# A change to a kernel

A Trainium2 kernel in raw Bass. Each change is traced through the code before it is run; then its result is given, and at the end why.

## The inputs

From the reference program:

~~~python
kernel_name = 'mk_macaron_d1_jaxref_r8_aeec90'
_drawn_inputs = setup_inputs
def setup_inputs(seed: int=0):
    np.random.seed(seed)
    _w = jnp.asarray
    def _L0_attn_setup():
        import jax, jax.numpy as jnp
        import numpy as np
        B, L, D, P = (4, 512, 128, 32)
        EPS = 1e-08
        def _feature_map(x):
            return jax.nn.elu(x) + 1.0
        key = jax.random.key(seed)
        kx, kq, kk, kv, kp = jax.random.split(key, 5)
        x = jax.random.normal(kx, (B, L, D), dtype=jnp.float32)
        scale = 1.0 / np.sqrt(D)
        Wq = jax.random.uniform(kq, (D, D), jnp.float32, -scale, scale)
        Wk = jax.random.uniform(kk, (D, D), jnp.float32, -scale, scale)
        Wv = jax.random.uniform(kv, (D, D), jnp.float32, -scale, scale)
        g = jax.random.normal(kp, (D, P), dtype=jnp.float32)
        proj, _ = jnp.linalg.qr(g, mode='reduced')
        return {'x': x, 'Wq': Wq, 'Wk': Wk, 'Wv': Wv, 'proj': proj}
    _L0_attn_in = _L0_attn_setup()
    def _L0_ffn_setup():
        import jax, jax.numpy as jnp
        import numpy as np
        D_MODEL = 128
        D_FF = 512
        N_EXPERTS = 4
        key = jax.random.key(seed)
        ks = jax.random.split(key, 8)
        s_in = 1.0 / np.sqrt(D_MODEL)
        s_ff = 1.0 / np.sqrt(D_FF)
        x = jax.random.normal(ks[0], (4, 256, D_MODEL), dtype=jnp.float32)
        W1 = jax.random.uniform(ks[1], (N_EXPERTS, D_MODEL, D_FF), jnp.float32, -s_in, s_in)
        b1 = jax.random.uniform(ks[2], (N_EXPERTS, D_FF), jnp.float32, -s_in, s_in)
        W2 = jax.random.uniform(ks[3], (N_EXPERTS, D_FF, D_MODEL), jnp.float32, -s_ff, s_ff)
        b2 = jax.random.uniform(ks[4], (N_EXPERTS, D_MODEL), jnp.float32, -s_ff, s_ff)
        Wg = jax.random.uniform(ks[5], (D_MODEL, N_EXPERTS), jnp.float32, -s_in, s_in)
        bg = jax.random.uniform(ks[6], (N_EXPERTS,), jnp.float32, -s_in, s_in)
        return {'x': x, 'W1': W1, 'b1': b1, 'W2': W2, 'b2': b2, 'Wg': Wg, 'bg': bg}
    _L0_ffn_in = _L0_ffn_setup()
    _d = {'L0_attn_x': _L0_attn_in['x'], 'L0_attn_Wq': _L0_attn_in['Wq'], 'L0_attn_Wk': _L0_attn_in['Wk'], 'L0_attn_Wv': _L0_attn_in['Wv'], 'L0_attn_proj': _L0_attn_in['proj'], 'L0_ffn_W1': _L0_ffn_in['W1'], 'L0_ffn_b1': _L0_ffn_in['b1'], 'L0_ffn_W2': _L0_ffn_in['W2'], 'L0_ffn_b2': _L0_ffn_in['b2'], 'L0_ffn_Wg': _L0_ffn_in['Wg'], 'L0_ffn_bg': _L0_ffn_in['bg']}
    _x0 = _d['L0_attn_x']
    _d['L0_attn_x'] = jax.random.normal(jax.random.fold_in(jax.random.key(seed), 1), (2, 2048, 128), dtype=_x0.dtype)
    del _x0
    return _d
def setup_inputs(seed=0):
    import zlib
    import numpy as np
    out = dict(_drawn_inputs(seed))
    spreads = {}
    factors = {}
    for name, (base, spread) in spreads.items():
        noise = np.random.default_rng([zlib.crc32(name.encode()), seed]).standard_normal(out[name].shape)
        drawn = base * np.exp(spread * noise) if base else spread * noise
        out[name] = jnp.asarray(drawn.astype(out[name].dtype))
    for name, factor in factors.items():
        out[name] = (out[name] * factor).astype(out[name].dtype)
    return out
~~~

## The kernel

This version passes the check below. Parts that the changes do not touch are left out, as marked.

~~~python
import concourse.bass as bass
from concourse import mybir
from contextlib import ExitStack
import itertools
class Stage:
    def __init__(self, sem):
        self.sem = sem
    def done(self, instruction):
        instruction.then_inc(self.sem, 1)
def need(eng, stage, j):
    if j >= 0:
        eng.wait_ge(stage.sem, j + 1)
class Chain:
    def __init__(self, eng, sem):
        self.eng, self.sem, self.n = eng, sem, 0
    def did(self, instruction, wait=True):
# ... lines 17 to 20 left out
def build(nc, x, wq, wk, wv, proj, w1, b1, w2, b2, wg, bg, out):
    f32, bf16, i32 = mybir.dt.float32, mybir.dt.bfloat16, mybir.dt.int32
    ALU, ACT, AX = mybir.AluOpType, mybir.ActivationFunctionType, mybir.AxisListType
    P = 128
    B, L, D = x.shape
    NE, _, F = w1.shape
    R = proj.shape[1]
    NC = F // P
    T = L // P
    V = T + NE - 1
    GS = 4
    NG = T // GS
    SW = F + NC + D
    WG = 96
# ... lines 35 to 37 left out
    BANK = 512
# ... lines 39 to 41 left out
    assert D == P and B == 2 and T % GS == 0 and GS * R == P and NE * T <= 256
# ... lines 43 to 48 left out
    with ExitStack() as ctx:
        def sb(name, shape, dt=f32):
            return ctx.enter_context(nc.sbuf_tensor(name, shape, dt))
        def several(name, shape, n, dt=f32):
            return [sb(f"{name}{i}", shape, dt) for i in range(n)]
        def sem(name):
            return ctx.enter_context(nc.semaphore(name))
# ... lines 56 to 66 left out
        Pr = sb("Pr", [P, R])
# ... lines 68 to 85 left out
        blocks = sb("blocks", [P, GS])
        same = sb("same", [P, P])
# ... lines 88 to 93 left out
        G0 = several("G0_", [P, T * RW], B)
        G1 = several("G1_", [P, T * RW], B)
        xn = several("xn", [P, D], NXN)
        hT_in = several("hT_in", [P, T * P], 2)
        slab = several("slab", [P, SW], NSLAB)
        hT = several("hT", [P, F], NHT)
        ST1 = several("ST1_", [P, T, 6], B)
        MV1 = several("MV1_", [P, T, 2], B)
        VE1 = several("VE1_", [P, T], B)
        RS1 = several("RS1_", [P, T], B)
        VE2 = several("VE2_", [P, T], B)
        xTs = several("xTs", [P, GS * P], 2)
        KQ = several("KQ", [P, 2, T * R], B)
# ... lines 107 to 113 stand in the diff
        QT = sb("QT", [P, NG * P])
        DEN = sb("DEN", [P, T])
        DENE = sb("DENE", [P, T])
        Z = sb("Z", [P, T])
        lgm, lg, eq, pref, wh, wh3 = (sb(n, [P, NE, T]) for n in ("lgm", "lg", "eq", "pref", "wh", "wh3"))
        top, first, pos = (sb(n, [P, T]) for n in ("top", "first", "pos"))
        hot = sb("hot", [P, NE, T], bf16)
        cum = sb("cum", [P, NE * T])
        pos_i, tile_i, slot_i = (sb(n, [P, T], i32) for n in ("pos_i", "tile_i", "slot_i"))
        nslot, one = sb("nslot", [P, T]), sb("one", [P, 1])
        away = sb("away", [P, GS, P], bf16)
        A1 = sb("A1", [P, T, T], bf16)
        AV = sb("AV", [P, T, 2, T], bf16)
# ... lines 127 to 139 left out
        S1, S2 = several_psum(ctx, nc, "S", 2, BANK, f32)
# ... lines 141 to 153 left out
        ffn = stages("ffn", "norm xT xTs up hT down res out")
        sd = stages("sd", "xT xTs mm")
        la = stages("la", "ve rstd kq exp kr z part parts gt gts kv kvs qT qTs")
        lb = stages("lb", "num x2 ve rstd")
        block = ctx.enter_context(nc.Block(no_gpsimd_drain=True))
        def ph_of(f, b):
            return 2 * f + b
        def g_rows(f, b):
            return (G0, G1)[f][b]
        def row(f, b, t, lo=0, n=D):
            return g_rows(f, b)[:, t * RW + lo:t * RW + lo + n]
        def cols(b, lo, n, c):
            return G0[b][:, :].rearrange("p (t c) -> p t c", c=RW)[:, lo:lo + n, c]
# ... lines 167 to 173 stand in the diff
        def group(ph, j):
            return ph * len(GROUPS) + j
        def group_of_tile(k):
            ph, t = divmod(k, T)
            return group(ph, max(j for j, (first, _) in enumerate(GROUPS) if first <= t))
        def norms_of(ph, v):
            def at(p):
                return NORM_EARLY if p in (1, 2) else NORM_LATE
            return ([(ph, t) for t in range(T) if at(ph)[t] == v and (ph, v) != (0, 0)] +
                    [(ph + 1, t) for t in range(T) if ph + 1 < 2 * B and at(ph + 1)[t] + V == v])
        def tau(ph, t):
            return ph * T + t
        def full(s):
            return V <= s < 3 * V and 4 <= s % V < 12
# ... lines 188 to 193 left out
        def need_hots(eng, r, g):
            if g < hots_of(r):
                need(eng, rt["sl"], sum(hots_of(i) for i in range(r)) + g)
            else:
                need(eng, rt["sla"], far_hots(r, g))
        def chunk_ahead(s, lead):
            ph, v = divmod(s + lead, V)
            return (ph, v) if ph < 2 * B and v % CHUNK == 0 else None
        def loaded(eng, table, ph, lo, unit):
            f, b = divmod(ph, 2)
            _, values = nc.values_load_multi_w_load_instructions(
                table[f][b][0:1, lo:lo + CHUNK], engines=[eng.engine], min_val=0, max_val=(NE - 1) * unit,
                skip_runtime_bounds_check_because="DVE keeps experts within 0..NE-1 and tiles within 0..T-1")
# ... lines 207 to 220 stand in the diff
            H = T // 2
            w1_v = W1[:, :].rearrange("p (e k) -> p e k", e=NE)
            w2_v = W2[:, :].rearrange("p (c e d) -> p e c d", e=NE, d=D)
            def load_x(b, i):
                n = T // XN[b]
                eng.dma_start(X0[b][:, i * n:(i + 1) * n, :], x_b[b][:, i * n:(i + 1) * n, :]).then_inc(s_x[b][i], 16)
            def load_w2(e):
                eng.dma_start(w2_v[:, e, :, :], w2[e, :, :].rearrange("(c p) d -> p c d", p=P)).then_inc(s_w["w2"], 16)
            def store_x(b, h):
                for i in range(h * XN[b] // 2, (h + 1) * XN[b] // 2):
                    eng.wait_ge(s_x[b][i], 16)
                eng.dma_start(rows0_v[b][:, h * H:(h + 1) * H, 0:D], X0[b][:, h * H:(h + 1) * H, :]).then_inc(s_rows0[b], 16)
            def store_stats(b, h):
# ... lines 234 to 240 left out
            eng.dma_start(w1_v[:, :, F + NC:SW], b2.unsqueeze(0).to_broadcast([P, NE, D])).then_inc(s_w["b2"], 16)
# ... lines 242 to 254 left out
            def copy_slab(s):
                ph, v = divmod(s, V)
                if v % CHUNK == (s == 1):
                    need(eng, rt["visit"], ph)
                    v -= v % CHUNK
                    offs.update({ph * V + v + i: e for i, e in enumerate(loaded(eng, v_slab, ph, v, SW))})
# ... lines 261 to 272 left out
            for s in range(2 * B * V):
                ph, v = divmod(s, V)
                if s + SLAB_LEAD < 2 * B * V:
# ... lines 276 to 283 left out
        def _(eng):
# ... lines 285 to 289 left out
            eng.memset(blocks[:, :], 1.0).then_inc(s_const, 1)
# ... lines 291 to 296 left out
            eng.affine_select(out=blocks[:, :], in_=blocks[:, :], compare_op=ALU.is_ge, fill=0.0, base=0,
                              pattern=[[-R, GS]], channel_multiplier=1).then_inc(s_const, 1)
# ... lines 299 to 303 left out
            eng.affine_select(out=blocks[:, :], in_=blocks[:, :], compare_op=ALU.is_ge, fill=0.0, base=R - 1,
                              pattern=[[R, GS]], channel_multiplier=-1).then_inc(s_const, 1)
# ... lines 306 to 309 left out
            for i in range(GS):
                eng.wait_ge(s_same, i + 1)
                eng.affine_select(out=same[:, :].rearrange("p (c r) -> p c r", r=R),
                                  in_=same[:, :].rearrange("p (c r) -> p c r", r=R), compare_op=ALU.not_equal, fill=1.0,
                                  base=-i * R, pattern=[[0, GS], [-1, R]], channel_multiplier=1).then_inc(s_same, 1)
# ... lines 315 to 318 left out
            def pow_la(b, g):
                lo, hi = g * GS, (g + 1) * GS
                need(eng, la["ve"], b * NG + g)
                la["rstd"].done(eng.tensor_tensor(RS1[b][:, lo:hi], VE1[b][:, lo:hi], neghalf[:, lo:hi], ALU.pow))
            def pow_lb(b, g):
                lo, hi = g * GS, (g + 1) * GS
                need(eng, lb["ve"], b * NG + g)
                lb["rstd"].done(eng.tensor_tensor(cols(b, lo, GS, D + 1), VE2[b][:, lo:hi], neghalf[:, lo:hi], ALU.pow))
            issued = Stage(s_issued)
            count = itertools.count()
            def rested(columns):
                k = next(count)
                need(eng, issued, k - 1)
                if k:
                    eng.memset(rest[:, 0:columns], 0.0)
            def gather(f, b, t, second=False, columns=4 * P):
                if second:
                    next(count)
                else:
                    rested(columns)
                if t == 0:
                    need(eng, rt["src"], ph_of(f, b))
                    if f == 0:
                        eng.wait_ge(s_rows0[b], 64)
                    else:
                        eng.wait_ge(s_rows1[b], 16 * NG)
                eng.indirect_dma_start(out=row(f, b, t, 0, RW), out_offset=None, in_=(rows0, rows1)[f][b],
                                       in_offset=bass.IndirectOffsetOnAxis(ap=src[f][b][:, t:t + 1], axis=0),
                                       engine_sem=issued.sem)\
                   .then_inc(s_gather[b][t], 16)
            def scatter(b, t, second=False, columns=4 * P):
                if second:
                    next(count)
                else:
                    rested(columns)
                need(eng, ffn["out"], ph_of(1, b) * V + t + NE - 1)
                index = G1[b][:, t * RW + D + 2:t * RW + D + 3].bitcast(i32)
                eng.indirect_dma_start(out=out_rows, out_offset=bass.IndirectOffsetOnAxis(ap=index, axis=0),
                                       in_=row(1, b, t), in_offset=None, engine_sem=issued.sem).then_inc(s_scatter, 16)
            def begun(s):
                need(eng, ffn["out"], s - 1)
            def midway(s):
                need(eng, ffn["up"], min(s + UP_LEAD, 2 * B * V - 1))
            def attention_pow(ph, v):
# ... lines 363 to 370 stand in the diff
                need(eng, rt["a1"], r)
                need(eng, rt["inv"], r - 1)
                eng.tensor_tensor(AV[:, :, 1, :], A1[:, :, :], lane_f[:, 0:T].unsqueeze(2).to_broadcast([P, T, T]), ALU.mult)\
                   .then_inc(s_av, 1)
            def gather_first(f, b, s, k):
                gather(f, b, 3 * k // 2)
                if k % 2:
# ... lines 378 to 386 stand in the diff
            for t in range(EARLY0):
                gather(0, 0, t)
            for v in range(V):
                s = v
                begun(s)
                if v in (1, 2):
                    pow_front(1, v - 1)
                if v + EARLY0 < T:
                    gather(0, 0, v + EARLY0, second=v in (1, 2))
                if v == HOT0 + 2:
                    place_tiles(1)
                if v >= FIRST0:
                    gather(0, 1, v - FIRST0)
# ... lines 400 to 419 stand in the diff
                attention_pow(2, v)
                for t in SCATTERS.get(v, ()):
                    scatter(0, t)
                if v == HOT1 + 1:
                    place_tiles(3)
# ... lines 425 to 437 stand in the diff
            chain = Chain(eng, s_dve)
            did = chain.did
            eng.wait_ge(s_const, 17)
            eng.memset(ones_b[:, :], 1.0).then_inc(s_constd, 1)
            eng.memset(zeros[:, :], 0.0).then_inc(s_constd, 1)
            eng.memset(Wkq[:, 2 * R + NE:WG], 0.0).then_inc(s_constd, 1)
            eng.tensor_copy(below_b[:, :], below[:, :]).then_inc(s_constd, 1)
            eng.tensor_copy(lane_b[:, :], lane_i[:, :]).then_inc(s_constd, 1)
            eng.tensor_copy(lane_f[:, :], lane_i[:, 0:VW]).then_inc(s_constd, 1)
            eng.tensor_copy(part1[:, :], part_i[:, :]).then_inc(s_constd, 1)
            eng.tensor_copy(exp_no[:, :, :], exp_no_i[:, :, :]).then_inc(s_constd, 1)
            eng.tensor_copy(q0[:, :], q0_i[:, :]).then_inc(s_constd, 1)
            eng.memset(one[:, :], 1.0).then_inc(s_constd, 1)
# ... lines 451 to 456 left out
            def front_variance(b, h):
                lo, hi = h * T // 2, (h + 1) * T // 2
                S = ST0[b]
                did(eng.tensor_tensor(rb_[:, lo:hi], S[:, lo:hi, 1], S[:, lo:hi, 4], ALU.subtract), False)
                did(eng.tensor_tensor(rc[:, lo:hi], S[:, lo:hi, 2], S[:, lo:hi, 5], ALU.add), False)
                did(eng.tensor_tensor(ra[:, lo:hi], S[:, lo:hi, 1], S[:, lo:hi, 4], ALU.add))
                did(eng.tensor_tensor(rd[:, lo:hi], rb_[:, lo:hi], rb_[:, lo:hi], ALU.mult), False)
                did(eng.tensor_scalar(MR0[b][:, lo:hi, 0], ra[:, lo:hi], 0.5, None, ALU.mult), False)
                did(eng.tensor_scalar(re[:, lo:hi], rc[:, lo:hi], 1.0 / D, EPS_LN, ALU.mult, ALU.add))
                ln0["ve"].done(eng.scalar_tensor_tensor(out=VE0[b][:, lo:hi], in0=rd[:, lo:hi], scalar=0.25,
                                                        in1=re[:, lo:hi], op0=ALU.mult, op1=ALU.add))
            def split_b2(step):
# ... lines 469 to 475 left out
                if step == 3:
                    did(eng.tensor_tensor(B2l[:, :], B2f[:, :], B2m[:, :], ALU.subtract), False)
                    did(eng.tensor_scalar(B2h[:, :], B2h[:, :], ident[0:3, 0:1], None, ALU.mult))
                if step == 4:
                    did(eng.scalar_tensor_tensor(out=B2m[:, :], in0=B2m[:, :], scalar=ident[0:3, 1:2], in1=B2h[:, :],
                                                 op0=ALU.mult, op1=ALU.add))
                if step == 5:
                    eng.scalar_tensor_tensor(out=B2s[0:3, :], in0=B2l[:, :], scalar=ident[0:3, 2:3], in1=B2m[:, :],
                                             op0=ALU.mult, op1=ALU.add).then_inc(s_foldd, 1)
# ... lines 485 to 487 left out
            def center_qkv():
                eng.wait_ge(s_w["w3"], 48)
                did(eng.tensor_reduce(W3m[:, :], W3[:, :, :], AX.X, ALU.add))
                eng.scalar_tensor_tensor(out=W3[:, :, :], in0=W3m[:, :].unsqueeze(2).to_broadcast([P, 3, D]),
                                         scalar=-1.0 / D, in1=W3[:, :, :], op0=ALU.mult, op1=ALU.add)\
                   .then_inc(s_foldd, 1)
            def folded():
                eng.wait_ge(s_fold, 2)
                eng.tensor_copy(Wkq[:, 0:2 * R], TR[:, 0:2 * R]).then_inc(s_foldd, 1)
# ... lines 497 to 499 left out
                eng.tensor_copy(Wkq[:, 2 * R:2 * R + NE], Wg[:, 0:NE]).then_inc(s_foldd, 1)
            def te(a):
                return a[:, :, :].rearrange("p e t -> p t e")
            def over_e(a):
                return a[:, :].unsqueeze(1).to_broadcast([P, NE, T])
            def route_hot(f, b):
                ph = ph_of(f, b)
                if f == 0:
                    need(eng, fr["mm"], b * NG + NG - 1)
                    need(eng, ln0["rstd"], 2 * b + 1)
                    logits, rstd = S1[:, 0:NE * T].rearrange("p (t e) -> p e t", e=NE), MR0[b][:, :, 1]
# ... lines 511 to 517 left out
                rt["lgm"].done(eng.tensor_tensor(lgm[:, :, :], logits, rstd.unsqueeze(1).to_broadcast([P, NE, T]), ALU.mult))
                need(eng, rt["lgm"], ph)
                did(eng.tensor_tensor(lg[:, :, :], lgm[:, :, :], Bg[:, :].unsqueeze(2).to_broadcast([P, NE, T]), ALU.add))
                did(eng.tensor_reduce(top[:, :], te(lg), AX.X, ALU.max))
                did(eng.tensor_tensor(eq[:, :, :], lg[:, :, :], over_e(top), ALU.is_ge))
                did(eng.scalar_tensor_tensor(out=pref[:, :, :], in0=eq[:, :, :], scalar=-8.0, in1=exp_no[:, :, :],
                                             op0=ALU.mult, op1=ALU.add))
                did(eng.tensor_reduce(first[:, :], te(pref), AX.X, ALU.min))
                rt["hot"].done(eng.tensor_tensor(hot[:, :, :], pref[:, :, :], over_e(first), ALU.is_equal))
            def route_slots(f, b):
# ... lines 528 to 534 left out
                did(eng.tensor_tensor(wh3[:, :, :], wh[:, :, :], hot[:, :, :], ALU.mult), False)
# ... lines 536 to 541 left out
                rt["neg"].done(eng.tensor_scalar(nslot[:, :], slot_i[:, :], -1.0, None, ALU.mult))
                eng.wait_ge(s_av, 2 * ph)
                rt["a1"].done(eng.tensor_tensor(A1[:, :, :], tile_i[:, :].unsqueeze(2).to_broadcast([P, T, T]),
                                                lane_f[:, 0:T].unsqueeze(1).to_broadcast([P, T, T]), ALU.is_equal))
            def route_hots(r):
                for c in range(0, hots_of(r) * GS, GS):
                    rt["sl"].done(eng.tensor_tensor(SL[:, c:c + GS, :],
                                                    slot_i[:, c:c + GS].unsqueeze(2).to_broadcast([P, GS, P]),
                                                    lane_b[:, :].unsqueeze(1).to_broadcast([P, GS, P]), ALU.is_equal))
            def visit_tables(f, b):
# ... lines 552 to 555 left out
                did(eng.tensor_tensor(ge[:, :, :], lane_f[:, :].unsqueeze(1).to_broadcast(over_v),
                                      vis[:, :].unsqueeze(2).to_broadcast(over_v), ALU.is_ge))
                did(eng.tensor_reduce(exf[:, :], ge[:, :, :].rearrange("p e v -> p v e"), AX.X, ALU.add))
                did(eng.scalar_tensor_tensor(out=qv[:, :], in0=exf[:, :], scalar=-float(P), in1=q0[:, :], op0=ALU.mult,
                                             op1=ALU.add), False)
                for table, unit in ((v_slab, SW), (v_exp, D)):
                    did(eng.tensor_scalar(table[f][b][:, :], exf[:, :], float(unit), None, ALU.mult), False)
                rt["visit"].done(eng.tensor_scalar(v_row[f][b][:, :], exf[:, :], float(RW), None, ALU.mult))
            def visit_masks(f, b):
# ... lines 565 to 567 left out
                did(eng.tensor_tensor(ge2[:, :, :], qv[:, :].unsqueeze(1).to_broadcast(over_v),
                                      ends.unsqueeze(2).to_broadcast(over_v), ALU.is_ge))
                did(eng.tensor_reduce(own[:, :], ge2[:, :, :].rearrange("p e v -> p v e"), AX.X, ALU.add))
                did(eng.tensor_tensor(own[:, :], own[:, :], exf[:, :], ALU.is_equal))
                did(eng.tensor_scalar(mask[f][b][:, :], own[:, :], 0.5, None, ALU.mult))
            def route_src(f, b):
                ph = ph_of(f, b)
                need(eng, rt["inv"], ph)
                rt["tab"].done(eng.tensor_copy(tab[:, :, :], S2[:, 0:2 * T].rearrange("p (c t) -> p c t", t=T)))
                need(eng, rt["tab"], ph)
                did(eng.scalar_tensor_tensor(out=tok[:, :], in0=tab[:, 0, :], scalar=float(T), in1=tab[:, 1, :],
                                             op0=ALU.mult, op1=ALU.add))
                rt["src"].done(eng.tensor_scalar(src[f][b][:, :], tok[:, :], -float(T), None, ALU.add))
            at = {}
            def load_rows(ph, v):
                f, b = divmod(ph, 2)
                at.update({ph * V + v + i: (v + i) * RW - e for i, e in enumerate(loaded(eng, v_row, ph, v, RW))})
            def norm(ph, t):
# ... lines 586 to 590 left out
                ffn["norm"].done(eng.tensor_scalar(xn[k % NXN][:, :], row(f, b, t), row(f, b, t, D, 1), row(f, b, t, D + 1, 1),
                                                   ALU.subtract, ALU.mult))
            def residual(s):
                ph, v = divmod(s, V)
# ... lines 595 to 600 left out
                r = g_rows(f, b)[:, bass.ds(at[s], D)]
                ffn["res"].done(eng.scalar_tensor_tensor(out=r, in0=slab[s % NSLAB][:, F + NC:SW],
                                                         scalar=mask[f][b][:, v:v + 1], in1=r, op0=ALU.mult, op1=ALU.add))
            def finish(s):
                ph, v = divmod(s, V)
                f, b = divmod(ph, 2)
                need(eng, ffn["down"], s)
                if s + RES_LEAD <= 2 * B * V and not full(s + RES_LEAD - 1):
# ... lines 609 to 611 left out
                r = g_rows(f, b)[:, bass.ds(at[s], D)]
                ffn["out"].done(eng.scalar_tensor_tensor(out=r, in0=DN[s % 2][:, 0:D], scalar=mask[f][b][:, v:v + 1],
                                                         in1=r, op0=ALU.mult, op1=ALU.add))
            def la_stat(b, t):
                need(eng, ffn["out"], b * V + t + NE - 1)
                did(eng.bn_stats(ST1[b][:, t, :], row(0, b, t)), False)
            def la_variance(b, g):
# ... lines 619 to 622 left out
                la["ve"].done(eng.tensor_scalar(VE1[b][:, lo:hi], MV1[b][:, lo:hi, 1], EPS_LN, None, ALU.add))
            def la_scaled(b, g):
                lo = g * GS * R
                need(eng, sd["mm"], b * NG + g)
                need(eng, la["rstd"], b * NG + g)
                S = S1[:, 0:GS * WG].rearrange("p (t k) -> p t k", k=WG)
                o = KQ[b][:, :, lo:lo + GS * R].rearrange("p c (t r) -> p t c r", r=R)
                rs = RS1[b][:, g * GS:(g + 1) * GS].unsqueeze(2).unsqueeze(3).to_broadcast([P, GS, 2, R])
                did(eng.tensor_copy(LGX[b][:, g * GS:(g + 1) * GS, :], S[:, :, 2 * R:2 * R + NE]), False)
                did(eng.tensor_tensor(o, S[:, :, 0:2 * R].rearrange("p t (c r) -> p t c r", r=R), rs, ALU.mult))
                la["kq"].done(eng.tensor_scalar(KM[b][:, :, lo:lo + GS * R], KQ[b][:, :, lo:lo + GS * R], 0.0, None, ALU.min))
            def la_features(b, g_lo, g_hi):
                for g in range(g_lo, g_hi):
                    lo, hi = g * GS * R, (g + 1) * GS * R
                    need(eng, la["exp"], b * NG + g)
                    did(eng.scalar_tensor_tensor(out=KQ[b][:, :, lo:hi], in0=KQ[b][:, :, lo:hi], scalar=0.0,
                                                 in1=KM[b][:, :, lo:hi], op0=ALU.max, op1=ALU.add))
                    if g == 0:
                        need(eng, la["part"], b - 1)
                    la["kr"].done(eng.tensor_tensor(KR[:, lo:hi].rearrange("p (t r) -> p t r", r=R),
                                                    KQ[b][:, 0, lo:hi].rearrange("p (t r) -> p t r", r=R),
                                                    RS1[b][:, g * GS:(g + 1) * GS].unsqueeze(2).to_broadcast([P, GS, R]),
                                                    ALU.mult))
            def la_z(b, g_lo, g_hi):
                lo, hi = g_lo * GS, g_hi * GS
                q = KQ[b][:, 1, lo * R:hi * R].rearrange("p (t r) -> p t r", r=R)
                did(eng.tensor_reduce(DEN[:, lo:hi], q, AX.X, ALU.add))
                did(eng.tensor_scalar(DENE[:, lo:hi], DEN[:, lo:hi], EPS_Z, None, ALU.add))
                did(eng.reciprocal(Z[:, lo:hi], DENE[:, lo:hi]))
                la["z"].done(eng.tensor_tensor(q, q, Z[:, lo:hi].unsqueeze(2).to_broadcast([P, hi - lo, R]), ALU.mult))
            def la_gt(b):
                need(eng, la["gt"], b)
                need(eng, la["kv"], b - 1)
                la["gts"].done(eng.tensor_copy(GT[:, :], S2[:, 0:P]))
            def la_kv(b):
                need(eng, la["kv"], b)
                need(eng, lb["num"], b * NG - 1)
# ... lines 660 to 667 stand in the diff
                r = G0[b][:, :].rearrange("p (t c) -> p t c", c=RW)[:, lo:hi, 0:D]
                lb["x2"].done(eng.tensor_tensor(r, S1[:, :].rearrange("p (t d) -> p t d", d=D), r, ALU.add))
                need(eng, lb["x2"], b * NG + g)
                for t in range(lo, hi):
                    did(eng.bn_stats(ST1[b][:, t, :], row(0, b, t)), t == hi - 1)
                for t in range(lo, hi):
                    did(eng.bn_aggr(row(0, b, t, D, 2), ST1[b][:, t, :]), t == hi - 1)
                lb["ve"].done(eng.tensor_scalar(VE2[b][:, lo:hi], cols(b, lo, GS, D + 1), EPS_LN, None, ALU.add))
            H = T // 2
            center_gate()
            front_stats(0, 0, GS)
            front_stats(0, GS, H)
            front_variance(0, 0)
# ... lines 681 to 691 left out
            route_src(0, 0)
# ... lines 693 to 703 left out
            for s in range(RES_LEAD):
                residual(s)
            norm(0, 4)
            for s in range(2 * B * V):
                ph, v = divmod(s, V)
                f, b = divmod(ph, 2)
                finish(s)
                if ph in (1, 2):
                    o = ph - 1
                    if v == 1:
                        la_scaled(o, NG - 1)
                    if v == 2:
                        la_features(o, NG - 1, NG)
# ... lines 717 to 729 stand in the diff
                for ahead in norms_of(ph, v):
                    norm(*ahead)
                if s + RES_LEAD < 2 * B * V and not full(s + RES_LEAD):
                    residual(s + RES_LEAD)
                if (ahead := chunk_ahead(s, RES_LEAD + 1)):
                    load_rows(*ahead)
                if ph == 0 and 11 <= v < 17:
                    split_b2(v - 11)
                if f == 0:
                    for t in stats_of(ph, v):
                        la_stat(b, t)
                    for g in range(NG - 1):
                        if v == VAR_AT[ph][g]:
                            la_variance(b, g)
                        if v == SCALED_AT[ph][g]:
                            la_scaled(b, g)
                if f == 0 and v == 18:
                    la_variance(b, NG - 1)
                if ph in (1, 2):
                    if v == 0:
# ... lines 750 to 764 stand in the diff
        @block.tensor
        def _(eng):
            def busy(n):
                for _ in range(n):
                    eng.matmul(DN[0][:, 0:P], mean_w[:, :], mean_w[:, :], start=True, stop=True)
            def front_turn(k):
                b, g = divmod(k, NG)
                eng.wait_ge(s_x[b][g * XN[b] // NG], 16)
                need(eng, fr["xTs"], k - 2)
                for i in range(GS):
                    n = eng.transpose(U[k % 2][:, i * P:(i + 1) * P], X0[b][:, g * GS + i, :], ident[:, :])
                fr["xT"].done(n)
            def front_gate(k):
# ... lines 778 to 780 left out
                for i in range(GS):
                    c = (g * GS + i) * NE
                    n = eng.matmul(S1[:, c:c + WG], xTs[k % 2][:, i * P:(i + 1) * P], Wg[:, :], start=True, stop=True)
                fr["mm"].done(n)
            def fold():
# ... lines 786 to 788 left out
                eng.matmul(TR[:, 0:R], W3[:, 0, :], Pr[:, :], start=True, stop=True)
                eng.matmul(TR[:, R:2 * R], W3[:, 1, :], Pr[:, :], start=True, stop=True)
# ... lines 791 to 793 left out
            def counts(ph):
                need(eng, rt["hot"], ph)
                h = hot[:, :, :].rearrange("p e t -> p (e t)")
                eng.matmul(S2[:, 0:NE * T], ones_b[:, :], h, start=True, stop=True)
                rt["cnt"].done(eng.matmul(S2[:, 256:256 + NE * T], below_b[:, :], h, start=True, stop=True))
            def inverse(ph, c_lo, c_hi):
                if c_lo == 0:
                    need(eng, rt["cb"], ph)
                    eng.wait_ge(s_av, 2 * ph + 2)
                for t in range(c_lo * GS, c_hi * GS):
                    if t % GS == 0:
                        need_hots(eng, ph, t // GS)
                    i = eng.matmul(S2[:, 0:2 * T], SL[:, t, :], AV[:, t, :, :].rearrange("p c t -> p (c t)"),
                                   start=(t == 0), stop=(t == T - 1))
                if c_hi == NG:
                    rt["inv"].done(i)
            expert_at = {}
            def load_visits(ph, v):
                need(eng, rt["visit"], ph)
                expert_at.update({ph * V + v + i: e for i, e in enumerate(loaded(eng, v_exp, ph, v, D))})
# ... lines 814 to 821 left out
            def up(s):
                ph, v = divmod(s, V)
# ... lines 824 to 840 left out
            def side_turn(b, g):
                k = b * NG + g
                need(eng, ffn["out"], b * V + g * GS + GS - 1 + NE - 1)
# ... lines 844 to 847 left out
                else:
                    need(eng, la["kq"], k - 1)
                for i in range(GS):
                    n = eng.transpose(S1[:, i * P:(i + 1) * P], row(0, b, g * GS + i), ident[:, :])
                sd["xT"].done(n)
            def side_kq(b, g):
                k = b * NG + g
                need(eng, sd["xTs"], k)
                for i in range(GS):
                    n = eng.matmul(S1[:, i * WG:(i + 1) * WG], xTs[k % 2][:, i * P:(i + 1) * P], Wkq[:, :], start=True,
                                   stop=True)
                sd["mm"].done(n)
            def la_sum(b, g_lo, g_hi):
                if g_lo == 0:
                    need(eng, rt["tab"], b + 1)
                for t in range(g_lo * GS, g_hi * GS):
                    if t % GS == 0:
                        need(eng, la["kr"], b * NG + t // GS)
                    c = t % GS * R
                    i = eng.matmul(S2[c:c + R, 0:P], KR[:, t * R:(t + 1) * R], row(0, b, t), start=(t < GS), stop=(t >= T - GS))
                if g_hi == NG:
                    la["part"].done(i)
            def la_fold(b):
                need(eng, la["parts"], b)
                eng.wait_ge(s_same, GS + 1)
                la["gt"].done(eng.matmul(S2[:, 0:P], PT[:, :], same[:, :], start=True, stop=True))
            def la_q(b):
                need(eng, la["z"], 2 * b + 1)
                for g in range(NG):
                    i = eng.transpose(S1[:, g * P:(g + 1) * P], KQ[b][:, 1, g * P:(g + 1) * P], ident[:, :])
                la["qT"].done(i)
            def la_kv(b):
                need(eng, la["gts"], b)
                la["kv"].done(eng.matmul(S2[:, P:P + D + NE], GT[:, :], WvT[:, :], start=True, stop=True))
            def lb_num(b, g):
                need(eng, la["kvs"], b)
# ... lines 884 to 890 stand in the diff
            busy(7)
            eng.wait_ge(s_const, 17)
            eng.wait_ge(s_w["wg"], 16)
            eng.matmul(TR[:, 0:NE], mean_w[:, :], Wg[:, 0:NE], start=True, stop=True).then_inc(s_fold, 1)
            front_turn(0)
            busy(5)
            front_turn(1)
            eng.wait_ge(s_foldd, 1)
            front_gate(0)
            front_turn(2)
            front_gate(1)
            front_turn(3)
            front_gate(2)
# ... lines 904 to 907 left out
            counts(0)
# ... lines 909 to 913 left out
            inverse(0, 0, NG)
# ... lines 915 to 926 left out
            eng.wait_ge(s_w["w2"], 16 * NE)
            for s in range(2 * B * V):
                ph, v = divmod(s, V)
                down(s)
                for ahead in groups_of(ph, v):
                    turn_in(*ahead)
                hot_at = HOT0 if ph == 0 else HOT1
                if ph in (1, 2):
                    o = ph - 1
                    if v == 0:
                        side_turn(o, NG - 1)
                    if v == 1:
                        side_kq(o, NG - 1)
# ... lines 940 to 950 stand in the diff
                if (ahead := chunk_ahead(s, UP_LEAD + 1)):
                    load_visits(*ahead)
                if ph < B and v in TURNS:
                    side_turn(ph, TURNS.index(v))
                if ph < B and v - 1 in TURNS:
                    side_kq(ph, TURNS.index(v - 1))
                if ph in (1, 2):
                    if v == 1:
                        la_sum(o, 0, 2)
                    if v == 2:
# ... lines 961 to 968 stand in the diff
            eng.dma_start(Bg[:, :], bg.unsqueeze(0).to_broadcast([P, NE])).then_inc(s_w["bg"], 16)
            for i, w in enumerate((wk, wq, wv)):
                eng.dma_start(W3[:, i, :], w).then_inc(s_w["w3"], 16)
            eng.dma_start(Pr[:, :], proj).then_inc(s_w["pr"], 16)
            eng.dma_start(B2f[:, :], b2.rearrange("e d -> (e d)").unsqueeze(0).to_broadcast([3, NE * D])).then_inc(s_w["b2f"], 16)
            eng.dma_start(B1r[:, :], b1.rearrange("e (c p) -> (e c) p", p=P)).then_inc(s_w["b1"], 16)
            eng.wait_ge(s_const, 7)
            eng.activation(warm[:, :], neghalf[:, 0:1], ACT.Gelu).then_inc(s_warm, 1)
            def front_copy(k):
                need(eng, fr["xT"], k)
                need(eng, fr["mm"], k - 2)
                fr["xTs"].done(eng.activation(xTs[k % 2][:, :], U[k % 2][:, :], ACT.Copy))
            def copy_in(ph, j):
# ... lines 982 to 991 left out
            def side_copy(k):
# ... lines 993 to 996 left out
                sd["xTs"].done(eng.activation(xTs[k % 2][:, :], S1[:, :], ACT.Copy))
# ... lines 998 to 1011 left out
            def la_exp(b, g_lo, g_hi):
                for g in range(g_lo, g_hi):
                    lo, hi = g * GS * R, (g + 1) * GS * R
                    need(eng, la["kq"], b * NG + g)
                    la["exp"].done(eng.activation(KM[b][:, :, lo:hi], KM[b][:, :, lo:hi], ACT.Exp))
            def la_part(b):
                need(eng, la["part"], b)
                need(eng, la["gt"], b - 1)
                la["parts"].done(eng.activation(PT[:, :], S2[:, 0:P], ACT.Copy))
            def la_q(b):
                need(eng, la["qT"], b)
                need(eng, lb["num"], b * NG - 1)
                la["qTs"].done(eng.activation(QT[:, :], S1[:, :], ACT.Copy))
# ... lines 1025 to 1039 left out
            for s in range(2 * B * V):
                ph, v = divmod(s, V)
# ... lines 1042 to 1056 left out
                if s + UP_LEAD < 2 * B * V and not (late and v < 2):
# ... lines 1058 to 1060 left out
                hot_at = HOT0 if ph == 0 else HOT1
                if ph < B + 1 and v == hot_at + 2:
# ... lines 1063 to 1067 left out
def several_psum(ctx, nc, name, n, width, dt):
    return [ctx.enter_context(nc.psum_tensor(f"{name}{i}", [128, width], dt)) for i in range(n)]
# ... lines 1070 to 1087 left out
~~~

## The check

Each version is built for the chip and then run in the instruction-level simulator with its race detector on. The run must end, and the outputs must be finite and agree with the reference within bounds. A version can fail by a data race, a semaphore race, a deadlock, NaN or inf, wrong values, a read of memory that it has not written, or a refusal by the build. The simulator fills memory that was never written with NaN and refuses most reads of bytes that still belong to an earlier tile.

## Change 1, to the kernel above

~~~diff
--- before.py
+++ after.py
@@ -107,7 +107,7 @@
         KM = several("KM", [P, 2, T * R], B)
         KR = sb("KR", [P, T * R])
         GT, PT = sb("GT", [P, P]), sb("PT", [P, P])
-        KV = sb("KV", [P, GS, D])
+        KV = sb("KV", [P, D])
         KVg = sb("KVg", [P, GS, NE])
         LGX = several("LGX", [P, T, NE], B)
         lgn = sb("lgn", [P, NE, T])
@@ -167,7 +167,7 @@
         GROUPS = ((0, 1), (1, 1), (2, 1), (3, 1), (4, 1), (5, 1), (6, 2), (8, 2), (10, 2), (12, 2), (14, 2))
         GROUP_AT = (-4, -3, -2, -1, 0, 1, 2, 4, 6, 8, 10)
         NORM_LATE = (-5, -4, -3, -2, -1, 0, 1, 1, 2, 3, 4, 5, 6, 7, 8, 9)
-        NORM_EARLY = (-5, -4, -3, -2, -1, 0, 0, 1, 1, 2, 2, 3, 4, 5, 7, 9)
+        NORM_EARLY = (-5, -4, -3, -2, -1, 0, 0, 1, 1, 2, 2, 3, 4, 5, 6, 6)
         def groups_of(ph, v):
             return ([(ph, j) for j, at in enumerate(GROUP_AT) if at == v] +
                     [(ph + 1, j) for j, at in enumerate(GROUP_AT) if at + V == v and ph + 1 < 2 * B])
@@ -207,14 +207,14 @@
             return [e.with_bounds(min_val=max(0, v - T + 1) * unit, max_val=min(NE - 1, v) * unit)
                     for v, e in zip(range(lo, V), values)]
         UP_LEAD, RES_LEAD, SLAB_LEAD = 3, 2, 5
-        HOT0, HOT1 = 4, 8
+        HOT0, HOT1 = 4, 7
         FIRST0, FIRST1 = HOT0 + 4, HOT1 + 4
         TURNS = (9, 12, 15)
-        VAR_AT = ((7, 11, 15), (7, 12, 15))
+        VAR_AT = ((7, 11, 15), (10, 12, 15))
         SCALED_AT = ((10, 13, 16), (11, 14, 16))
         def stats_of(ph, v):
-            if ph == 1 and 8 <= v <= 12:
-                return range(GS, 2 * GS + 1) if v == 12 else ()
+            if ph == 1 and 8 <= v <= 13:
+                return {10: range(4, 7), 11: (7,), 13: (8, 9)}.get(v, ())
             return range(v - NE, T) if v == V - 1 else (v - NE,) if v >= NE else ()
         @block.sync
         def _(eng):
@@ -363,8 +363,12 @@
                 o = ph - 1
                 if ph < B and v == V - 1:
                     pow_la(ph, NG - 1)
-                if ph > 0 and 4 <= v < 4 + NG:
-                    pow_lb(o, v - 4)
+                if ph > 0 and v == 4:
+                    pow_lb(o, 0)
+                if ph == 2 and v == 4:
+                    scatter(0, 0)
+                if ph > 0 and 4 <= v < 3 + NG:
+                    pow_lb(o, v - 3)
                 if ph < B and v in VAR_AT[ph]:
                     pow_la(ph, VAR_AT[ph].index(v))
             def place_tiles(r):
@@ -378,9 +382,8 @@
                     midway(s)
                     gather(f, b, 3 * k // 2 + 1)
             EARLY0, NEXT0, NEXT1 = 8, V - FIRST0, 3 * (V - FIRST1) // 2
-            SCATTERS = {v: (v - 4,) for v in range(4, 12)}
-            DONE0, PAIRS1 = 8, 10
-            LAST1 = 2 * (V - FIRST1)
+            SCATTERS = {5: (1,), 6: (2,), 7: (3,), 8: (4,), 9: (5,), 10: (6,)}
+            DONE0, PAIRS1 = 7, 10
             pow_front(0, 0)
             pow_front(0, 1)
             place_tiles(0)
@@ -400,20 +403,20 @@
                 attention_pow(0, v)
             for v in range(V):
                 s = V + v
-                if v != FIRST1:
+                if v not in (FIRST1, FIRST1 + 1):
                     attention_pow(1, v)
                 begun(s)
                 if v + NEXT0 < T:
                     gather(0, 1, v + NEXT0)
-                if v == HOT1 + 2:
+                if v == HOT1 + 1:
                     place_tiles(2)
                 if v >= FIRST1:
                     gather_first(1, 0, s, v - FIRST1)
-                if v == FIRST1:
+                if v in (FIRST1, FIRST1 + 1):
                     attention_pow(1, v)
             for v in range(V):
                 s = 2 * V + v
-                if v <= FIRST1:
+                if v < FIRST1:
                     begun(s)
                 if v + NEXT1 < T:
                     gather(1, 0, v + NEXT1)
@@ -425,13 +428,8 @@
                 if v >= FIRST1:
                     gather(1, 1, 2 * (v - FIRST1), columns=2 * P)
                     gather(1, 1, 2 * (v - FIRST1) + 1, columns=2 * P)
-            gather(1, 1, LAST1, columns=2 * P)
-            gather(1, 1, LAST1 + 1, columns=2 * P)
-            for t in range(DONE0, T, 2):
-                scatter(0, t, columns=2 * P)
-                scatter(0, t + 1, second=True)
-            for t in range(T):
-                scatter(1, t, second=(t % 2 == 1 or t > PAIRS1), columns=2 * P)
+            for k, (b, t) in enumerate([(0, t) for t in range(DONE0, T)] + [(1, t) for t in range(T)]):
+                scatter(b, t, second=(k % 2 == 1 or (b, t) > (1, PAIRS1)), columns=2 * P)
             eng.wait_ge(s_scatter, 16 * B * T)
         @block.vector
         def _(eng):
@@ -660,8 +658,7 @@
                 S = S2[:, P:P + D + NE]
                 did(eng.tensor_tensor(KVg[:, :, :], S[:, D:D + NE].unsqueeze(1).to_broadcast([P, GS, NE]),
                                       blocks[:, :].unsqueeze(2).to_broadcast([P, GS, NE]), ALU.mult))
-                la["kvs"].done(eng.tensor_tensor(KV[:, :, :], S[:, 0:D].unsqueeze(1).to_broadcast([P, GS, D]),
-                                                 blocks[:, :].unsqueeze(2).to_broadcast([P, GS, D]), ALU.mult))
+                la["kvs"].done(eng.tensor_copy(KV[:, :], S[:, 0:D]))
             def lb_x2(b, g):
                 lo, hi = g * GS, (g + 1) * GS
                 need(eng, lb["num"], b * NG + g)
@@ -717,13 +714,17 @@
                         la_z(o, NG - 1, NG)
                     if v == 3:
                         la_gt(o)
-                    if 4 <= v < 4 + NG:
-                        lb_x2(o, v - 4)
+                        la_kv(o)
+                    if v == 4:
+                        lb_x2(o, 0)
+                        lb_x2(o, 1)
+                    if v in (5, 6):
+                        lb_x2(o, v - 3)
                 r = (0, 1) if ph == 0 else (1, ph - 1)
                 hot_at = HOT0 if ph == 0 else HOT1
                 if ph < B + 1 and v == hot_at + 2:
                     route_hots(ph + 1)
-                if ph < B and v == hot_at + 4:
+                if ph < B + 1 and v == hot_at + 4:
                     route_src(*r)
                 if ph == 0 and v == 0:
                     norm(0, 5)
@@ -750,15 +751,11 @@
                         la_features(o, 0, NG - 1)
                     if v == 1:
                         la_z(o, 0, NG - 1)
-                    if v == 3:
-                        la_kv(o)
                 if ph < B + 1:
                     if v == hot_at:
                         route_hot(*r)
                     if v == hot_at + 1:
                         route_slots(*r)
-                    if ph == 2 and v == hot_at + 3:
-                        route_src(*r)
                     if v == hot_at + 5:
                         visit_tables(*r)
                         visit_masks(*r)
@@ -884,7 +881,9 @@
                 need(eng, la["qTs"], b)
                 need(eng, lb["x2"], b * NG + g - 1 if g else -1)
                 q = QT[:, g * P:(g + 1) * P]
-                eng.matmul(S1[:, :], q, KV[:, :, :].rearrange("p t d -> p (t d)"), start=True, stop=True)
+                for i in range(GS):
+                    at = slice(i * R, (i + 1) * R)
+                    eng.matmul(S1[:, i * D:(i + 1) * D], q[at, :], KV[at, :], start=True, stop=True)
                 lb["num"].done(eng.matmul(S2[:, 256 + g * GS * NE:256 + (g + 1) * GS * NE], q,
                                           KVg[:, :, :].rearrange("p t e -> p (t e)"), start=True, stop=True))
             eng.wait_ge(s_mean, 1)
@@ -940,11 +939,11 @@
                     if v == 3:
                         la_q(o)
                         la_fold(o)
-                    if 4 <= v < 4 + NG:
-                        lb_num(o, v - 4)
-                if ph < B + 1 and v == hot_at + 2:
+                    if v in (4, 5, 6):
+                        lb_num(o, (0, 2, 3)[v - 4])
+                if ph == 0 and v == hot_at + 2:
                     counts(ph + 1)
-                if ph < B and v == hot_at + 4:
+                if ph == 0 and v == hot_at + 4:
                     inverse(ph + 1, 2, 4)
                 if s + UP_LEAD < 2 * B * V:
                     up(s + UP_LEAD)
@@ -961,8 +960,14 @@
                         la_sum(o, 2, 4)
                     if v == 3:
                         la_kv(o)
-                if ph < B + 1 and v == hot_at + 3:
-                    inverse(ph + 1, 0, 4 if ph == 2 else 2)
+                    if v == 4:
+                        lb_num(o, 1)
+                    if v == hot_at + 2:
+                        counts(ph + 1)
+                    if v == hot_at + 4:
+                        inverse(ph + 1, 0, NG)
+                if ph == 0 and v == hot_at + 3:
+                    inverse(ph + 1, 0, 2)
         @block.scalar
         def _(eng):
             eng.dma_start(Wg[:, 0:NE], wg).then_inc(s_w["wg"], 16)
~~~

### Trace

1. Hunks in order.
- `KV` becomes `[P, D]`, one copy instead of four masked ones.
- `NORM_EARLY` moves tiles 14 and 15 to visit 6.
- `HOT1` 8→7. `VAR_AT[1][0]` 7→10. `stats_of` spreads stats 4..9.
- Pool: `pow_lb` pairing, scatter lists, `place_tiles(2)` at visit 8, `begun` range and final scatter loop.
- DVE: `la_kv` writes `KV` by `tensor_copy` and moves to visit 3. `lb_x2` 0 and 1 fall in visit 4. `route_src` is at `hot_at + 4` in every phase.
- PE: `lb_num` uses four matmuls on 32-row slices into S1 and is scheduled at visits 4, 4, 5, 6. `counts` and `inverse` follow `up` in phases 1 and 2.

2. Norms. T=16, V=19. Group (14, 2) turns at visit 10 and group (12, 2) at visit 8. Tiles 14 and 15 are normalised at visit 6, after gathers 14 and 15 (Pool visits 3 and 4 in phase 1; 2 and 3 in phase 2). The `xn` slot wait is in a line left out. PE can reach visit 8 once `finish` of visit 6 is done, and at visit 6 it has turned tiles 10 and 11, so no cycle shows.

3. Gathers. `FIRST1` = 11, so `gather_first` runs k = 0..7: tiles 0; 1,2; 3; 4,5; 6; 7,8; 9; 10,11. `NEXT1` = 12, so phase 2 continues with 12..15. For (1,1), visits 11..18 cover 0,1 up to 14,15, which replaces the removed `LAST1` pair exactly.

4. Scatters. Tile 0 is in `attention_pow` at phase 2, visit 4; tiles 1..6 are at visits 5..10; the tail starts at `DONE0` = 7 and covers 7..15, then 16 more. Total 32, so `16 * B * T` = 512 is met. Scatter 0 waits for out of 2V+3, finished before visit 4; scatter 6 waits for 2V+9.

5. Stats in phase 1. Visits 4..7 give tiles 0..3, visit 10 gives 4,5,6, visit 11 gives 7, visit 13 gives 8,9, visits 14..17 give 10..13, visit 18 gives 14,15. Tile 6 needs out 9, done at visit 10. Variance 0 at 10, 1 at 12 and 2 at 15 each follow their four tiles. `pow_la(1, 0)` at Pool visit 10 precedes `la_scaled(1, 0)` at visit 11; `pow_la(1, 1)` at 12 sits behind `midway` on up(V+15), which PE issues at visit 12 before `side_turn(1, 1)`. No cycle.

6. Does DVE stall at visit 3? `la_gt` waits for `la_fold`, before `up` on PE. `la_kv` waits for PE `la_kv` after up(6). Tile 6 turned at visit 2 from a norm at visit 0, so up(6) owes nothing to later DVE work. `KV` keeps its guard `need(eng, lb["num"], b * NG - 1)`.

7. Does DVE stall at visit 4? PE issues lb_num(0), up(7), then lb_num(1), which waits for x2 of group 0. DVE `lb_x2(o, 0)` raises x2 before `lb_x2(o, 1)` waits for num 1. Tile 7 was turned at visit 2. Pool takes `pow_lb` 0, then 1, after the matching `ve`. Visits 5 and 6 do groups 2 and 3. The chain moves.

8. Routing. `route_hot` at visit 7 follows lb group 3 of visit 6. `route_slots` at visit 8 depends on `counts` at PE visit 9 (its wait is among lines left out). PE visit 9 first does down(9), up(12) and in phase 1 `side_turn(1, 0)`. The printed waits there need out 6 of that phase; tile 12 turned at visit 8 from a norm at visit 4. All precede the stall. `counts` overwrites S2[:,256:320] only after `rt["hot"]`, hence after the logits were consumed. `inverse` at visit 11 needs AV from `place_tiles(2)` at Pool visit 8, and `route_src` at DVE visit 11 needs it; up(14) in between uses a tile turned at visit 10. Closed.

9. Values of the new product. Formerly column block i of S1 was q.T @ (KV masked by `blocks[:, i]`), where the mask keeps partitions 32i..32i+31. Now block i is q[32i:32i+32].T @ KV[32i:32i+32]. The sums agree. Each `start=True` clears bits over the bank but leaves data, and the column blocks 0:128, 128:256, 256:384, 384:512 are disjoint, so the numbers are right if writes land. Both operands start at the same partition, 0/32/64/96, which is legal.

10. Where do these four writes go? `S1, S2 = several_psum(ctx, nc, "S", 2, BANK, f32)` with BANK 512 makes S1 2048 bytes, one bank. The operands start at SBUF partitions 0, 32, 64 and 96, so the matmuls occupy four different row tiles, each contracting 32 rows and writing all 128 partitions. The Trainium skill, in "TensorE: Matmul & The Clock Gate", states that matmuls on distinct row groups run concurrently, starting about 4 ns apart.

11. Is anything between them? The loop issues `eng.matmul(S1[:, i * D:(i + 1) * D], q[at, :], KV[at, :], start=True, stop=True)` four times with no increment and no wait; `lb["num"]` is raised only by the S2 matmul that follows. The Trainium skill, in "PSUM — Partial Sum Buffer", says that different row tiles may not access one bank at the same time, that software must synchronise them, and that fp32 writes of at least 4 columns raise the collision. Here each writes 128 columns. Disjoint columns give no protection, because the conflict goes by bank × quadrant. In-order completion does not separate overlapping streams.

12. Do other printed matmuls share this? `la_sum` writes S2[c:c+R] from full 128-row operands: different column tiles, one row span, allowed. The old `lb_num` contracted all 128 rows, one row tile. The overlap is new with this change.

13. Weighing: schedules, counts and values close on the printed lines. The unsynchronised row-tile writes into S1's single bank do not, and they occur in every `lb_num`, first in phase 1 visit 4. The forecast is a PSUM bank conflict reported as a data race. The remaining doubt is whether the detector models conflicts between row tiles on the one tensor queue; if not, the version would likely pass.

Verdict before the run: it fails with a data race (chance of passing: 36 in 100).

### Result

The version failed with a data race.

~~~text
PsumBankConflict: PSUM bank conflict (core 0): PE WRITE(S0) and the earlier PE WRITE(S0) both use PSUM bank 6, partitions 0-31, and nothing orders them: the earlier instruction is PE instruction #417 and engine PE is only synchronized with PE instructions through #409. PSUM collision: two Tensor Engine matmuls from different row tiles (stationary operands at SBUF partitions 0 and 32, tiling mode 32x128) write the same PSUM bank quadrant (partitions 0-127 and 0-127) without ordering. The PE array runs different row tiles of one tiling mode concurrently; on trn2 this is NRT error 1004 (PSUM_COLLISION) at 4 or more fp32 columns per matmul and silently wrong sums at 1-2 columns.
Prior Instruction I-4931 :  PE Matmult wait:S[s_la_qTs]>=1 out=[dt.float32@S0_set:[[512, 128], [1, 128]]] in=[dt.float32@KV_set:[[128, 32], [1, 128]], dt.float32@QT_set:[[512, 32], [1, 128]]] start_tensor_calc=True stop_tensor_calc=True tile_size=(32, 128) tile_position=(0, 0) 
Current Instruction I-4932 :  PE Matmult out=[dt.float32@S0_set+128:[[512, 128], [1, 128]]] in=[dt.float32@KV_set+4096:[[128, 32], [1, 128]], dt.float32@QT_set+16384:[[512, 32], [1, 128]]] start_tensor_calc=True stop_tensor_calc=True tile_size=(32, 128) tile_position=(32, 0) 
~~~

## Trying a fix

Steps 10 and 11 found this: instructions I-4931 and I-4932 are the first two matmuls of `lb_num`, row tiles (0, 0) and (32, 0), both writing `S0`, bank 6. Each needs a completion wait on its predecessor; that keeps the smaller `KV` and the row slices.

~~~diff
--- before.py
+++ after.py
@@ -155,5 +155,5 @@
         sd = stages("sd", "xT xTs mm")
         la = stages("la", "ve rstd kq exp kr z part parts gt gts kv kvs qT qTs")
-        lb = stages("lb", "num x2 ve rstd")
+        lb = stages("lb", "tile num x2 ve rstd")
         block = ctx.enter_context(nc.Block(no_gpsimd_drain=True))
         def ph_of(f, b):
@@ -884,5 +884,7 @@
                 for i in range(GS):
                     at = slice(i * R, (i + 1) * R)
-                    eng.matmul(S1[:, i * D:(i + 1) * D], q[at, :], KV[at, :], start=True, stop=True)
+                    k = (b * NG + g) * GS + i
+                    need(eng, lb["tile"], k - 1)
+                    lb["tile"].done(eng.matmul(S1[:, i * D:(i + 1) * D], q[at, :], KV[at, :], start=True, stop=True))
                 lb["num"].done(eng.matmul(S2[:, 256 + g * GS * NE:256 + (g + 1) * GS * NE], q,
                                           KVg[:, :, :].rearrange("p t e -> p (t e)"), start=True, stop=True))
~~~

Groups run in order 0 to 3 for both batches, so `k` rises by one per matmul and the count ends at 32. Each wait names an increment already issued, so no deadlock follows. The S2 matmul uses all rows and another bank. Risks are the left-out body of `stages`, the extra semaphore, and a later fault in the moved schedule that the conflict hid; the printed waits make that unlikely. Chance of passing: 82 in 100.

The patched version passed the check.

The first slice, `k` = 0, has no predecessor and takes no wait. The run confirms that a completion wait before each later slice clears the conflict and that stage `tile` adds no deadlock; the patched version was not run on a chip. The patch cures the fault and keeps the `KV` of `[P, D]`. It gives up the overlap of the four row tiles. In groups 1 to 3 the wait at `i` = 0 adds no order beyond the `lb["x2"]` wait. No other printed place needs the same mend.

## Why change 1 failed

The deciding rule is in the Trainium skill's page "PSUM — Partial Sum Buffer": different row tiles may not write one bank and quadrant at the same time, and software has to order them. Before the change, one matmul contracting all 128 rows wrote S1 in each group, so there was no second row tile to order. A chip would be harmed: the page reports error 1004 for such writes at 4 or more fp32 columns.

The trace in hindsight. The forecast was right, and steps 10 and 11 decided it. Step 1 is false where it says that the DVE's `la_kv` "moves to visit 3": it ran at visit 3 before, and the change only moves it earlier within that visit, to directly after `la_gt(o)`. The forecast does not rest on this. The result settles the doubt in step 13: the detector does model row tiles on the one tensor queue. Steps 2 and 8 rested partly on left-out lines, as they said. The patched version keeps the new schedule and passed, so no deadlock or wrong value came of it in the simulator.

To carry over. When a full-height matmul is split into slices starting at SBUF partitions 0, 32, 64 and 96, check whether the pieces write the same PSUM bank and quadrants with nothing ordering them; disjoint columns and issue order on the tensor queue do not separate different row tiles.
